# A change to a kernel

A Trainium2 kernel in raw Bass. Each change is traced through the code before it is run; then its result is given, and at the end why.

## The inputs

From the reference program:

~~~python
kernel_name = 'mk_prb_d2_jaxref_r8_d4ea92'
~~~

The reference program's inputs, by name, type and shape:

~~~text
L0_attn_hidden_states: float32 [1, 1024, 512]
L0_attn_up_w: float32 [128, 512]
L0_attn_gate_w: float32 [128, 512]
L0_attn_local_point: float32 [128]
L0_attn_local_approx_output: float32 [512, 128]
L0_attn_fuse_weight: float32 [512, 128, 6]
L0_attn_discount_factor: float32 [6]
L0_attn_ffn_gate_w: float32 [1248, 512]
L0_attn_ffn_up_w: float32 [1248, 512]
L0_attn_ffn_down_w: float32 [512, 1248]
L0_ffn_W_base: float32 [512, 512]
L0_ffn_b_base: float32 [512]
L0_ffn_W_router: float32 [8, 512]
L0_ffn_b_router: float32 [8]
L0_ffn_lora_A: float32 [8, 512, 16]
L0_ffn_lora_B: float32 [8, 16, 512]
L1_attn_W_in: float32 [2048, 512]
L1_attn_conv_w: float32 [1024, 4]
L1_attn_conv_b: float32 [1024]
L1_attn_W_x: float32 [64, 1024]
L1_attn_W_dt: float32 [1024, 32]
L1_attn_b_dt: float32 [1024]
L1_attn_A_log: float32 [1024, 16]
L1_attn_D: float32 [1024]
L1_attn_W_out: float32 [512, 1024]
L1_ffn_w: float32 [512, 512]
L1_ffn_b: float32 [512]
L1_ffn_lora_a: float32 [512, 16]
L1_ffn_lora_b: float32 [16, 512]
~~~

## The kernel

This version passes the check below. Parts that the changes do not touch are left out, as marked.

~~~python
from contextlib import ExitStack
import concourse.bass as bass
from concourse import mybir
F32 = mybir.dt.float32
ALU = mybir.AluOpType
ACT = mybir.ActivationFunctionType
AX_X = mybir.AxisListType.X
P = 128
T = 1024
TB = 256
NB = T // TB
TC = TB // P
H = 512
KH = H // P
F = 1280
NF = F // P
# ... lines 17 to 20 left out
DI = 1024
NJ = DI // P
NS = 16
NH = NS // 2
NK = 2 * NJ
KC = 4
RT = 32
RX = 16
LORA_SCALE = 2.0
A_LOG_MAX = 80.0
SP_OPS = 10
FLOOR = -40.0
CW = 1024
UPG, BASE, GU, WXP, F1, WO, WX = 0, 1, 3, 13, 14, 16, 20
NCHUNK = 24
RING = 4
C_LORA_A, C_LORA_B, C_LAO, C_FUSE = 0, 512, 1024, 1536
C_ROUTER = C_FUSE + G * H
C_ALOG = C_ROUTER + KH * E
C_LA1 = C_ALOG + NJ * NS
C_VEC = C_LA1 + KH * RX
V_LP, V_B0, V_CW, V_CB, V_BDT, V_D, V_B1 = 0, 1, 5, 37, 45, 53, 61
V_DISC, V_BR = 65, 71
# ... lines 44 to 146 stand in the diff
        def bank(name, shape=(P, 2, TB)):
            return ctx.enter_context(nc.psum_tensor(name, list(shape), F32))
        def sem(name):
            return ctx.enter_context(nc.semaphore(name))
# ... lines 151 to 158 stand in the diff
        cm = sb("cm", [P, G])
        nlp = sb("nlp", [P, 1])
        ones8 = sb("ones8", [P, E])
        cum = sb("cum", [P, TC, E])
        x_sb = sb("x_sb", [P, KH, TB])
        xn0 = sb("xn0", [P, KH, TB])
        sq = sb("sq", [P, KH, TB])
# ... lines 166 to 168 left out
        keep = sb("keep", [P, TB])
        q = sb("q", [P, G, TB])
# ... lines 171 to 185 stand in the diff
        xb = sb("xb", [P, TB])
# ... lines 187 to 193 stand in the diff
        c0 = sb("c0", [P, 2, NH])
        hprev = sb("hprev", [P, NJ, NS])
# ... lines 196 to 204 stand in the diff
        mean_w = cst[:, K_MEAN:K_MEAN + P]
        rms_w = cst[:, K_RMS:K_RMS + P]
        inv_k = cst[:, K_INV:K_INV + E]
        lora_a = resw[:, C_LORA_A:C_LORA_A + KH * P].rearrange("p (k m) -> p k m", k=KH)
        lora_b = resw[:, C_LORA_B:C_LORA_B + H]
        lao = resw[:, C_LAO:C_LAO + H]
        fuse = resw[:, C_FUSE:C_FUSE + G * H].rearrange("p (g m) -> p g m", g=G)
        router = resw[:, C_ROUTER:C_ROUTER + KH * E].rearrange("p (k m) -> p k m", k=KH)
        a_log = resw[:, C_ALOG:C_ALOG + NJ * NS]
# ... lines 214 to 224 stand in the diff
        s_gatew = [sem("s_gatew0"), sem("s_gatew1")]
        s_basew, s_f1w, s_wo = sem("s_basew"), sem("s_f1w"), sem("s_wo")
        s_x = sem("s_x")
        s_mean = [sem("s_mean0"), sem("s_mean1")]
        s_xc = [sem("s_xc0"), sem("s_xc1")]
        s_sq = [sem("s_sq0"), sem("s_sq1")]
        s_var = [sem("s_var0"), sem("s_var1")]
        s_rstd = [sem("s_rstd0"), sem("s_rstd1")]
# ... lines 233 to 235 left out
        s_lora, s_wt, s_hw = sem("s_lora"), sem("s_wt"), sem("s_hw")
        s_gu, s_gcl, s_sig, s_silu, s_h, s_down = (sem("s_gu"), sem("s_gcl"), sem("s_sig"), sem("s_silu"),
                                                  sem("s_h"), sem("s_down"))
        s_acc0, s_x1, s_keepx = sem("s_acc0"), sem("s_x1"), sem("s_keepx")
        s_winx, s_xpad, s_conv, s_csig, s_u, s_halo = (sem("s_winx"), sem("s_xpad"), sem("s_conv"), sem("s_csig"),
                                                       sem("s_u"), sem("s_halo"))
        s_ssm, s_ssq, s_rms, s_rr, s_bct = sem("s_ssm"), sem("s_ssq"), sem("s_rms"), sem("s_rr"), sem("s_bct")
        s_bc, s_bce = sem("s_bc"), sem("s_bce")
# ... lines 244 to 255 stand in the diff
            def ring_used(kind, i, c):
                sem_, n = {UPG: (s_ud, c + 1), BASE: (s_basew, 2 * c + i + 1), GU: (s_gu, NF * c + i + 1),
# ... lines 258 to 267 stand in the diff
                    elif kind == "dg_a":
                        after(sp, s_dg, NJ * c + i - 1)
                        sp.dma_start(gate_sb[:, i % 2, :], gate_w[i]).then_inc(s_gatew[i % 2], 16)
                    else:
                        if len(ahead) >= RING:
                            ring_used(*ahead[-RING])
                        slot = first % RING
# ... lines 275 to 299 stand in the diff
            def norm_sum(l, c, out, src):
                for k in range(KH):
                    m = mm(out, mean_w, src[:, k, :], k == 0, k == KH - 1)
                return m
            def step(s, i, c, t):
                if s in ("mean0", "mean1"):
                    l = int(s[-1])
# ... lines 307 to 316 stand in the diff
                    pe.wait_ge(s_sq[l], c + 1)
                    norm_sum(l, c, small[:, 1, :], sq).then_inc(s_var[l], 1)
                elif s == "router":
# ... lines 320 to 342 left out
                elif s == "gu":
                    if i == 0:
                        pe.wait_ge(s_uds, 3 * c + 3)
# ... lines 346 to 360 stand in the diff
                            for mt in range(KH):
                                m = mm(acc[mt // 2][:, mt % 2, :], w[:, k, mt * P:(mt + 1) * P],
                                       xn0[:, 2 * kk + k, :], kk == 0 and k == 0 and mt % 2 == 0, False)
                        m.then_inc(s_basew, 1)
                elif s == "down":
                    pe.wait_ge(s_h, NF * c + i + 1)
                    pe.wait_ge(s_downw[i % 2], 16 * (NF // 2) * c + 16 * (i // 2 + 1))
# ... lines 368 to 386 left out
                elif s == "winx":
                    pe.wait_ge(s_xn[1], c + 1)
# ... lines 389 to 399 stand in the diff
                    w_x = chunk(t).rearrange("p (k m) -> p k m", k=NJ)
                    for k in range(NJ):
                        pe.wait_ge(s_u, NJ * c + k + 1)
                        m = mm(small[:, 0, :], w_x[:, k, :], u[:, k, :], k == 0, k == NJ - 1)
                    m.then_inc(s_ssm, 1)
                elif s == "rms":
# ... lines 406 to 453 stand in the diff
                            for mt in range(KH):
                                m = mm(acc[mt // 2][:, mt % 2, :], w[:, k, mt * P:(mt + 1) * P],
                                       xn1[:, 2 * kk + k, :], kk == 0 and k == 0 and mt % 2 == 0, False)
# ... lines 457 to 473 stand in the diff
            V.memset(hprev[:, :, :], 0.0).then_inc(s_setup_dve, 1)
            V.memset(dA[:, :, :, 0:1], 0.0).then_inc(s_setup_dve, 1)
            V.memset(ones8[:, :], 1.0).then_inc(s_setup_dve, 1)
            V.memset(xpad[:, :, 0:KC - 1], 0.0).then_inc(s_halo, 1)
            dve.wait_ge(s_res, 16 * NRESDMA)
            V.tensor_scalar(negA[:, :, :].rearrange("p j n -> p (j n)"), a_log, A_LOG_MAX, None,
                            ALU.min).then_inc(s_setup_dve, 1)
            V.tensor_scalar(nlp[:, :], vec(V_LP), -1.0, None, ALU.mult).then_inc(s_setup_dve, 1)
            dve.wait_ge(s_setup_act, 2)
            V.tensor_scalar(negA[:, :, :], negA[:, :, :], -1.0, None, ALU.mult).then_inc(s_setup_dve, 1)
            def step(s, i, c, _n):
                if s in ("mean0", "mean1"):
                    l = int(s[-1])
# ... lines 487 to 492 stand in the diff
                                    ALU.subtract).then_inc(s_xc[l], 1)
                elif s in ("var0", "var1"):
# ... lines 495 to 497 left out
                    V.tensor_tensor(xn[:, :, :], xn[:, :, :], rstd[:, :].unsqueeze(1).to_broadcast([P, KH, TB]),
                                    ALU.mult).then_inc(s_xn[l], 1)
                elif s == "router":
                    dve.wait_ge(s_router, c + 1)
                    at = SP_OPS * c
# ... lines 503 to 525 left out
                elif s == "power":
                    dve.wait_ge(s_uds, 3 * c + 3)
                    V.tensor_scalar(keep[:, :], keep[:, :], THD, None, ALU.is_le).then_inc(s_pow, 1)
                    for g in range(G):
                        if g:
                            dve.wait_ge(s_pow, 9 * c + g + 1)
                        V.tensor_tensor(q[:, g, :], q[:, g - 1, :] if g else up[:, :], delta[:, :],
                                        ALU.mult).then_inc(s_pow, 1)
                    for n, g in enumerate(range(MIN_ORDER, G)):
                        dve.wait_ge(s_pow, 9 * c + 7)
                        V.scalar_tensor_tensor(q[:, g, :], q[:, g, :], cm[:, g:g + 1], keep[:, :], ALU.mult,
                                               ALU.mult).then_inc(s_pow, 1)
                elif s == "experts":
                    dve.wait_ge(s_wt, c + 1)
# ... lines 540 to 551 stand in the diff
                    for mt in range(KH):
                        V.scalar_tensor_tensor(x_sb[:, mt, :], acc[mt // 2][:, mt % 2, :], vec(V_B0 + mt),
                                               x_sb[:, mt, :], ALU.add, ALU.add).then_inc(s_x1, 1)
                elif s == "conv":
                    dve.wait_ge(s_xpad, 4 * c + i + 1)
                    after(dve, s_u, NJ * c + 2 * i - 2 if i > 1 else NJ * c)
                    for tap in range(KC + 1):
                        for d in range(2):
# ... lines 560 to 566 left out
                            elif tap < KC:
                                V.scalar_tensor_tensor(acc_, xpad[:, j, tap:tap + TB], vec(V_CW + KC * j + tap),
                                                       acc_, ALU.mult, ALU.add).then_inc(s_conv, 1)
                            else:
                                V.tensor_scalar(acc_, acc_, FLOOR, None, ALU.max).then_inc(s_conv, 1)
                    if i == 3:
                        V.tensor_copy(xpad[:, :, 0:KC - 1], xpad[:, :, TB:TB + KC - 1]).then_inc(s_halo, 1)
                elif s == "rms":
# ... lines 575 to 587 stand in the diff
                    V.tensor_scalar(ww[:, :], ee[:, :], 1.0, None, ALU.add).then_inc(s_w, 1)
                    dve.wait_ge(s_w, 2 * NJ * c + 2 * i + 1)
                    V.scalar_tensor_tensor(ee[:, :], ww[:, :], -1.0, ee[:, :], ALU.add,
                                           ALU.subtract).then_inc(s_w, 1)
                elif s == "dg_c":
                    dve.wait_ge(s_ln, NJ * c + i + 1)
                    V.scalar_tensor_tensor(xb[:, :], xb[:, :], 0.0, ww[:, :], ALU.max, ALU.add).then_inc(s_m, 1)
                elif s == "mul":
# ... lines 596 to 607 stand in the diff
                    dve.wait_ge(s_c0, NK * c + i + 1)
                    dve.wait_ge(s_mul, NK * c + i + 1)
                    V.tensor_tensor(bs[:, i % 4, :, 0:1], bs[:, i % 4, :, 0:1], c0[:, i % 2, :].unsqueeze(2),
                                    ALU.add).then_inc(s_add0, 1)
                elif s == "scan":
                    dve.wait_ge(s_exp, NK * c + i + 1)
                    dve.wait_ge(s_add0, NK * c + i + 1)
# ... lines 615 to 638 stand in the diff
            act.preload_act_table_set("natural_log_exp_and_others")
            act.wait_ge(s_res, 16 * NRESDMA)
            A(cm[:, :], disc, ACT.Exp, scale=-1.0).then_inc(s_setup_act, 1)
            act.wait_ge(s_setup_dve, 4)
            A(negA[:, :, :], negA[:, :, :], ACT.Exp).then_inc(s_setup_act, 1)
            def sigmoid(out, src, sem_, at):
                A(out, src, ACT.Exp, scale=-1.0).then_inc(sem_, 1)
                act.wait_ge(sem_, at + 1)
                A(out, out, ACT.Ln, bias=1.0).then_inc(sem_, 1)
                act.wait_ge(sem_, at + 2)
# ... lines 649 to 662 stand in the diff
                    act.wait_ge(s_var[l], c + 1)
                    A(rstd[:, :], small[:, 1, :], ACT.Ln, bias=cst[:, K_EPS:K_EPS + 1]).then_inc(s_rstd[l], 1)
                    act.wait_ge(s_rstd[l], 2 * c + 1)
                    A(rstd[:, :], rstd[:, :], ACT.Exp, scale=-0.5).then_inc(s_rstd[l], 1)
                elif s == "updelta":
# ... lines 668 to 671 left out
                    A(delta[:, :], pair[0][:, 1, :], ACT.Identity, bias=nlp[:, :]).then_inc(s_uds, 1)
                    A(keep[:, :], pair[0][:, 1, :], ACT.Abs, bias=nlp[:, :]).then_inc(s_uds, 1)
                elif s == "power":
                    act.wait_ge(s_pow, 9 * c + 7)
                    for g in range(MIN_ORDER):
                        A(q[:, g, :], q[:, g, :], ACT.Copy, scale=cm[:, g:g + 1]).then_inc(s_tay, 1)
                elif s == "experts":
                    act.wait_ge(s_lora, c + 1)
# ... lines 680 to 690 stand in the diff
                        act.wait_ge(s_conv, 40 * c + 10 * i + 9 + d)
                        if j >= 2:
                            act.wait_ge(s_u, NJ * c + j - 1)
                        sigmoid(cs[:, d, :], cv[:, j % 4, :], s_csig, 3 * (NJ * c + j))
                elif s == "wx":
                    act.wait_ge(s_ssm, c + 1)
                    A(ssm, small[:, 0, :], ACT.Copy).then_inc(s_ssq, 1)
                    A(sq[:, 0, :], small[:, 0, :], ACT.Square).then_inc(s_ssq, 1)
                elif s == "rms":
                    act.wait_ge(s_rms, c + 1)
                    A(rr, small[:, 1, :], ACT.Ln, bias=cst[:, K_EPS + 1:K_EPS + 2]).then_inc(s_rr, 1)
# ... lines 702 to 715 stand in the diff
                    A(ee[:, :], ee[:, :], ACT.Exp, scale=-1.0).then_inc(s_e, 1)
# ... lines 717 to 765 stand in the diff
                    pool.wait_ge(s_hprev, NK * c + i + 1)
# ... lines 767 to 773 stand in the diff
    import concourse.bacc as _bacc
# ... lines 775 to 777 left out
    def rows(w, k):
        return w.reshape(k, P, -1).transpose(1, 0, 2).reshape(P, -1)
# ... lines 780 to 786 left out
    down = wide(a[_L0A + "ffn_down_w"], F).T
    base, w1, wo = a[_L0F + "W_base"].T, a[_L1F + "w"].T, a[_L1A + "W_out"].T
    w_in = a[_L1A + "W_in"].T
    chunks = np.zeros((NCHUNK, P, CW), f32)
    chunks[UPG] = rows(np.concatenate([a[_L0A + "up_w"].T, a[_L0A + "gate_w"].T], 1), KH)
# ... lines 792 to 796 left out
    chunks[WXP] = rows(wide(a[_L1A + "W_x"].T, P), NJ)
    for i in range(4):
# ... lines 799 to 805 stand in the diff
    res[:, C_LAO:C_LAO + H] = a[_L0A + "local_approx_output"].T
    res[:, C_FUSE:C_FUSE + G * H] = a[_L0A + "fuse_weight"].transpose(1, 2, 0).reshape(P, G * H)
# ... lines 808 to 820 left out
    cst = np.zeros((P, NCONST), f32)
    cst[:, K_ID:K_ID + P] = np.eye(P)
    cst[:, K_MEAN:K_MEAN + P] = 1.0 / H
    for lo, n in ((0, RT), (RT, NS), (RT + NS, NS)):
        cst[lo:lo + n, K_RMS + lo:K_RMS + lo + n] = 1.0 / n
    cst[:, K_INV:K_INV + E] = 1.0 / np.arange(1, E + 1)
# ... lines 827 to 833 stand in the diff
    args = [nc.dram_tensor(k, w.shape, F32, kind="ExternalInput").ap() for k, w in arrays.items()]
    out = nc.dram_tensor("out_t", (P, KH, T), F32, kind="ExternalOutput").ap()
# ... lines 836 to 839 left out
~~~

## The check

Each version is built for the chip and then run in the instruction-level simulator with its race detector on. The run must end, and the outputs must be finite and agree with the reference within bounds. A version can fail by a data race, a semaphore race, a deadlock, NaN or inf, wrong values, a read of memory that it has not written, or a refusal by the build. The simulator fills memory that was never written with NaN and refuses most reads of bytes that still belong to an earlier tile.

## Change 1, to the kernel above

~~~diff
--- before.py
+++ after.py
@@ -44,103 +44,107 @@
 NRES = C_VEC + V_BR + E
 K_ID, K_MEAN, K_RMS, K_INV, K_EPS = 0, 128, 256, 384, 392
 NCONST = 394
-def scan_order():
+def scan_slots():
     slots = []
     for k in range(NK):
-        j, early, late = k // 2, [], []
-        early.append(("add0", k))
+        j = k // 2
+        early = [("add0", k), ("scan", k)]
         if k % 2 == 0 and j + 1 < NJ:
             early.append(("dg_a", j + 1))
+        if k:
+            early.append(("fold", k - 1))
+        early += [("save", k), ("cmul", k)]
         if k + 1 < NK:
             early += [("exp", k + 1), ("mul", k + 1)]
-        early += [("scan", k), ("cmul", k)]
+        late = []
         if k % 2 == 0 and j + 1 < NJ:
             late += [("dg_b", j + 1), ("dg_c", j + 1)]
+        if k % 2 and k < NK - 3 or k == NK - 4:
+            late += [("skip", jj) for jj in ([j] if k < NK - 4 else [NJ - 2, NJ - 1])]
         if k >= 2:
             late.append(("red", k - 2))
             if k % 2:
                 late.append(("fin", (k - 3) // 2))
         slots.append((early, late))
-    slots.append(([("red", NK - 2), ("red", NK - 1), ("fin", NJ - 1)], []))
     return slots
-def layer0_order():
-    out = [("mean0", 0, 4), ("var0", 0, 4), ("router", 0, 4), ("updelta", 0, 8), ("lora", 0, 4), ("power", 0, 0),
-           ("experts", 0, 2), ("gu", 0, 8), ("base", 0, 16), ("gu", 1, 8), ("hmul", 0, 0)]
+SCAN_END = [("fold", NK - 1), ("red", NK - 2), ("red", NK - 1), ("fin", NJ - 1)]
+OUT_STEPS = [("prev", "wout", i, 8, 0) for i in range(4)] + [("prev", "out", 0, 0, 0), ("prev", "store", 0, 0, 0)]
+FFN1_STEPS = [("", "ffn1a", 0, 4, 0), ("", "ffn1", 0, 20, 0), ("", "keepx", 0, 0, 0)]
+def layer0_steps():
+    out = [("xload", 0, 6), ("mean0", 0, 8), ("var0", 0, 8), ("router", 0, 4), ("updelta", 0, 8), ("lora", 0, 4),
+           ("power", 0, 0), ("gu", 0, 8), ("base", 0, 16), ("experts", 0, 2), ("gu", 1, 8), ("gu", 2, 8), ("hmul", 0, 0)]
     for f in range(NF):
-        out.append(("down", f, 4))
-        if f + 2 < NF:
-            out.append(("gu", f + 2, 8))
+        if f + 3 < NF:
+            out.append(("gu", f + 3, 8))
         if f + 1 < NF:
             out.append(("hmul", f + 1, 0))
-    out += [("taylor", 0, 28), ("loraout", 0, 4), ("x1", 0, 0)]
-    return out
-def phase_a(with_layer0):
-    slots, rest = scan_order(), layer0_order() if with_layer0 else []
-    total, done, out = sum(w for _, _, w in rest) or 1, 0, []
-    for k, (early, late) in enumerate(slots):
-        out += early
-        while rest and (done < total * (k + 1) / NK or k >= NK - 1):
-            s, i, w = rest.pop(0)
-            done += w
-            out.append(("next", s, i))
-        out += late
-    return out
-def pre_order():
-    out = []
+        out.append(("down", f, 4))
+    return [("next",) + s + (0,) for s in out + [("taylor", 0, 28), ("loraout", 0, 4), ("x1", 0, 0)]]
+def pre_steps():
+    out = [("mean1", 0, 6, NK - 4), ("var1", 0, 6, 0)]
     for c in range(4):
-        out.append(("winx", c))
+        out.append(("winx", c, 8, 0))
         if c:
-            out.append(("conv", c - 1))
+            out.append(("conv", c - 1, 0, 0))
         if c > 1:
-            out.append(("csilu", c - 2))
-    out += [("conv", 3), ("csilu", 2), ("csilu", 3), ("wx", 0), ("rms", 0), ("dg_a", 0)]
-    out += [("bc", i) for i in range(4)] + [("dg_b", 0), ("dg_c", 0)] + [("bc", i) for i in range(4, 8)]
-    out += [("keepx", 0)]
-    out += [("exp", 0), ("mul", 0)] + [("bc", i) for i in range(8, 16)]
-    return out
-PROLOGUE = ([("next", s, i) for s, i, _ in layer0_order()] + [("next", "mean1", 0), ("next", "var1", 0)]
-            + [("next",) + s for s in pre_order()])
-OUT_STEPS = [("ffn1a", 0), ("ffn1", 0), ("next", "mean1", 0), ("wout", 0), ("wout", 1), ("next", "var1", 0),
-             ("wout", 2), ("wout", 3), ("out", 0)]
-BODY = ([("next", "xload", 0)] + phase_a(True) + OUT_STEPS + [("next",) + s for s in pre_order()] + [("store", 0)])
-LAST = phase_a(False) + [s for s in OUT_STEPS if s[0] != "next"] + [("store", 0)]
+            out.append(("csilu", c - 2, 0, 0))
+    out += [("conv", 3, 0, 0), ("csilu", 2, 0, 0), ("csilu", 3, 4, 0), ("wx", 0, 8, 0), ("rms", 0, 4, 0)]
+    out += [("dg_a", 0, 2, NK - 1), ("bc", 0, 8, 0), ("dg_b", 0, 0, 0), ("bc", 1, 8, 0), ("dg_c", 0, 0, 0),
+            ("exp", 0, 0, 0), ("mul", 0, 0, 0), ("bc", 2, 8, 0), ("bc", 3, 8, 0)]
+    return [("next",) + s for s in out]
+def spread(steps, total=None):
+    done, out, rest = 0, [], list(steps)
+    total = total or sum(s[3] for s in steps)
+    for k, (early, late) in enumerate(scan_slots()):
+        out += [("",) + s for s in early]
+        while rest and rest[0][4] <= k and (done < total * (k + 1) / NK or k == NK - 1):
+            w = rest.pop(0)
+            done += w[3]
+            out.append(w[:3])
+        out += [("",) + s for s in late]
+    assert not rest
+    return out + [("",) + s for s in SCAN_END]
+PROLOGUE = [s[:3] for s in layer0_steps()[1:] + pre_steps()]
+FIRST = spread(FFN1_STEPS + layer0_steps() + pre_steps())
+BODY = spread(OUT_STEPS + FFN1_STEPS + layer0_steps() + pre_steps())
+LAST = spread(OUT_STEPS + FFN1_STEPS, sum(s[3] for s in OUT_STEPS + FFN1_STEPS + layer0_steps() + pre_steps())) + [("",) + s[1:3] for s in OUT_STEPS]
+WHICH = {"next": 1, "": 0, "prev": -1}
 def streamed(order):
     out = []
-    for s in order:
-        nxt = s[0] == "next"
-        s, i = (s[1:] if nxt else s)[:2]
+    for which, s, i in order:
+        d = WHICH[which]
         if s in ("updelta", "wx"):
-            out.append(({"updelta": UPG, "wx": WXP}[s], 0, nxt))
+            out.append(({"updelta": UPG, "wx": WXP}[s], 0, d))
         elif s in ("base", "ffn1"):
-            out += [({"base": BASE, "ffn1": F1}[s], kk, nxt) for kk in range(2)]
+            out += [({"base": BASE, "ffn1": F1}[s], kk, d) for kk in range(2)]
         elif s in ("gu", "wout", "winx"):
-            out.append(({"gu": GU, "wout": WO, "winx": WX}[s], i, nxt))
+            out.append(({"gu": GU, "wout": WO, "winx": WX}[s], i, d))
         elif s in ("down", "dg_a"):
-            out.append((s, i, nxt))
+            out.append((s, i, d))
     return out
 def in_ring(order):
     return [c for c in streamed(order) if c[0] not in ("down", "dg_a")]
-def run(eng, step):
+def run(eng, stretch):
+    stretch(PROLOGUE, 0, -1, 0)
+    stretch(FIRST, N0, 0, 0)
+    with eng.Fori(1, NB - 1) as b:
+        stretch(BODY, N0 + N1, b, b - 1)
+    stretch(LAST, N0 + N1 + N2 * (NB - 2), NB - 1, 0)
+def stepper(step):
     def stretch(order, first, b, turns):
-        n = first
         for s in order:
-            nxt = s[0] == "next"
-            step(s[-2], s[-1], b + 1 if nxt else b, (n, turns))
-            n += len(in_ring([s]))
-    stretch(PROLOGUE, 0, -1, 0)
-    stretch(BODY, N0, 0, 0)
-    with eng.Fori(1, NB - 1) as b:
-        stretch(BODY, N0, b, b)
-    stretch(LAST, N0 + N1 * (NB - 1), NB - 1, 0)
-N0, N1 = len(in_ring(PROLOGUE)), len(in_ring(BODY))
-assert N1 % RING == 0
+            step(s[1], s[2], b + WHICH[s[0]], (first, turns))
+            first += len(in_ring([s]))
+    return stretch
+N0, N1, N2 = len(in_ring(PROLOGUE)), len(in_ring(FIRST)), len(in_ring(BODY))
+assert N2 % RING == 0 and in_ring(FIRST)[-RING:] == in_ring(BODY)[-RING:]
 def bc_rows(i):
     part, r = i // 4, 2 * (i % 4)
     return (part // 2) * NH + r, part % 2
 def after(eng, sem, n):
     if not isinstance(n, int) or n > 0:
         eng.wait_ge(sem, n)
-def build(nc, xT, chunks, down_w, gate_w, res, wdt, lb1, consts, outT):
+def build(nc, xT, chunks, down_w, gate_w, res, lb1, consts, outT):
     with ExitStack() as ctx:
         def sb(name, shape):
             return ctx.enter_context(nc.sbuf_tensor(name, shape, F32))
@@ -151,8 +155,7 @@
         ring = sb("ring", [P, RING, CW])
         resw = sb("resw", [P, NRES])
         down_sb = sb("down_sb", [P, 2, H])
-        gate_sb = sb("gate_sb", [P, 2, H])
-        wdt_sb = sb("wdt_sb", [RT, DI])
+        gate_sb = sb("gate_sb", [P, 2, H + P])
         lb1_sb = sb("lb1_sb", [RX, H])
         cst = sb("cst", [P, NCONST])
         negA = sb("negA", [P, NJ, NS])
@@ -171,15 +174,15 @@
         z8 = sb("z8", [P, TC, E])
         zs = sb("zs", [P, TC, E])
         tau = sb("tau", [P, TC])
-        wrep = sb("wrep", [P, TC, P])
         hw = sb("hw", [P, TB])
-        gcl = sb("gcl", [P, 2, TB])
-        sig = sb("sig", [P, 2, TB])
+        gcl = sb("gcl", [P, 3, TB])
+        sig = sb("sig", [P, 3, TB])
         h = sb("h", [P, 3, TB])
         xres = sb("xres", [P, KH, TB])
         xn1 = sb("xn1", [P, KH, TB])
         xpad = sb("xpad", [P, NJ, TB + KC - 1])
         u = sb("u", [P, NJ, TB])
+        z = sb("z", [P, NJ, TB])
         bct = sb("bct", [P, TB])
         Bb = sb("Bb", [P, NS, TB])
         Cb = sb("Cb", [P, NS, TB])
@@ -187,7 +190,7 @@
         ee = sb("ee", [P, TB])
         ww = sb("ww", [P, TB])
         gs = sb("gs", [P, TB])
-        gg = sb("gg", [P, 3, TB])
+        gg = sb("gg", [P, 4, TB])
         dt = sb("dt", [P, 2, TB])
         du = sb("du", [P, 2, TB])
         e0 = sb("e0", [P, 2, NS])
@@ -196,9 +199,10 @@
         dA = sb("dA", [P, 2, NH, TB])
         bs = sb("bs", [P, 4, NH, TB])
         fa = sb("fa", [P, TB])
-        ha = sb("ha", [RX, TB])
+        wrep = sig[:, 2, :].rearrange("p (a b) -> p a b", a=TC)
         cv, cs = q[:, 0:4, :], sig
         ssm, rr = h[:, 0, :], h[:, 1, :]
+        ha = hw[0:RX, :]
         def vec(i, rows=P):
             return resw[0:rows, C_VEC + i:C_VEC + i + 1]
         ident = cst[:, K_ID:K_ID + P]
@@ -214,11 +218,11 @@
         la1 = resw[:, C_LA1:C_LA1 + KH * RX].rearrange("p (k m) -> p k m", k=KH)
         disc = resw[:, C_VEC + V_DISC:C_VEC + V_DISC + G]
         b_router = resw[:, C_VEC + V_BR:C_VEC + V_BR + E]
-        pair = [bank("pair0"), bank("pair1")]
+        pair = [bank("pair0"), bank("pair1"), bank("pair2")]
         acc = [bank("acc0"), bank("acc1")]
         ybank = bank("ybank")
         small = bank("small")
-        side = [bank("side0"), bank("side1")]
+        side = bank("side")
         s_res, s_setup_act, s_setup_dve = sem("s_res"), sem("s_setup_act"), sem("s_setup_dve")
         s_chunk = [sem(f"s_chunk{i}") for i in range(RING)]
         s_downw = [sem("s_downw0"), sem("s_downw1")]
@@ -244,12 +248,12 @@
         s_dg, s_xb, s_gcg, s_e, s_w, s_ln, s_m = (sem("s_dg"), sem("s_xb"), sem("s_gcg"), sem("s_e"), sem("s_w"),
                                                   sem("s_ln"), sem("s_m"))
         s_dt, s_du, s_gsig, s_gg = sem("s_dt"), sem("s_du"), sem("s_gsig"), sem("s_gg")
-        s_e0, s_exp, s_c0, s_mul, s_add0, s_scan, s_hprev, s_cmul, s_red, s_fa, s_z = (
+        s_e0, s_exp, s_c0, s_mul, s_add0, s_scan, s_hprev, s_cmul, s_fold, s_skip, s_red, s_fa, s_z = (
             sem("s_e0"), sem("s_exp"), sem("s_c0"), sem("s_mul"), sem("s_add0"), sem("s_scan"), sem("s_hprev"),
-            sem("s_cmul"), sem("s_red"), sem("s_fa"), sem("s_z"))
-        s_ffn1a, s_ha, s_ffn1, s_acc1, s_out, s_store = (sem("s_ffn1a"), sem("s_ha"), sem("s_ffn1"), sem("s_acc1"),
-                                                         sem("s_out"), sem("s_store"))
-        NRESDMA = 4
+            sem("s_cmul"), sem("s_fold"), sem("s_skip"), sem("s_red"), sem("s_fa"), sem("s_z"))
+        s_ffn1a, s_ha, s_ffn1, s_out, s_store = (sem("s_ffn1a"), sem("s_ha"), sem("s_ffn1"), sem("s_out"),
+                                                 sem("s_store"))
+        NRESDMA = 3
         block = ctx.enter_context(nc.Block())
         @block.sync
         def _(sp):
@@ -258,10 +262,10 @@
                            WXP: (s_ssm, c + 1), F1: (s_f1w, 2 * c + i + 1), WO: (s_wo, 4 * c + i + 1),
                            WX: (s_winx, 4 * c + i + 1)}[kind]
                 sp.wait_ge(sem_, n)
-            def load(order, first, b, before):
+            def loads(order, first, b, before):
                 ahead = list(before)
-                for kind, i, nxt in streamed(order):
-                    c = b + 1 if nxt else b
+                for kind, i, d in streamed(order):
+                    c = b + d
                     if kind == "down":
                         after(sp, s_down, NF * c + i - 1)
                         sp.dma_start(down_sb[:, i % 2, :], down_w[i]).then_inc(s_downw[i % 2], 16)
@@ -275,25 +279,21 @@
                         sp.dma_start(ring[:, slot, :], chunks[kind + i]).then_inc(s_chunk[slot], 16)
                         ahead.append((kind, i, c))
                         first += 1
-            def tail(order, b):
-                return [(kind, i, b + 1 if nxt else b) for kind, i, nxt in in_ring(order)][-RING:]
+            def stretch(order, first, b, _turns):
+                before = {id(PROLOGUE): [], id(FIRST): PROLOGUE}.get(id(order), BODY)
+                loads(order, first, b, [(kind, i, b - 1 + d) for kind, i, d in in_ring(before)][-RING:])
             sp.dma_start(x_sb[:, :, :], xT[:, :, 0:TB]).then_inc(s_x, 16)
             sp.dma_start(cst[:, :], consts).then_inc(s_res, 16)
             sp.dma_start(resw[:, :], res).then_inc(s_res, 16)
-            sp.dma_start(wdt_sb[:, :], wdt).then_inc(s_res, 16)
             sp.dma_start(lb1_sb[:, :], lb1).then_inc(s_res, 16)
-            load(PROLOGUE, 0, -1, [])
-            load(BODY, N0, 0, tail(BODY, -1))
-            with sp.Fori(1, NB - 1) as b:
-                load(BODY, N0, b, tail(BODY, b - 1))
-            load(LAST, N0 + N1 * (NB - 1), NB - 1, tail(BODY, NB - 2))
+            run(sp, stretch)
             sp.wait_ge(s_store, 16 * NB)
         @block.tensor
         def _(pe):
             pe.wait_ge(s_res, 16 * NRESDMA)
             def chunk(n, more=0):
                 at = n[0] + more
-                pe.wait_ge(s_chunk[at % RING], 16 * (at // RING + 1) + 16 * (N1 // RING) * n[1])
+                pe.wait_ge(s_chunk[at % RING], 16 * (at // RING + 1) + 16 * (N2 // RING) * n[1])
                 return ring[:, at % RING, :]
             def mm(out, w, x, start, stop):
                 return nc.tensor.matmul(out, w, x, start=start, stop=stop, skip_group_check=True)
@@ -307,10 +307,9 @@
                     src = x_sb
                     if l == 0:
                         pe.wait_ge(s_x, 16 * c + 16)
-                        after(pe, s_bct, c)
+                        after(pe, s_ha, c)
                     else:
                         pe.wait_ge(s_x1, KH * c + KH)
-                        after(pe, s_ha, c)
                     norm_sum(l, c, small[:, 0, :], src).then_inc(s_mean[l], 1)
                 elif s in ("var0", "var1"):
                     l = int(s[-1])
@@ -346,15 +345,15 @@
                     elif i == 1:
                         pe.wait_ge(s_hw, c + 1)
                     else:
-                        pe.wait_ge(s_h, NF * c + i - 1)
+                        after(pe, s_h, NF * c + i - 2 if i > 2 else NF * c)
                     w = chunk(t).rearrange("p (k m) -> p k m", k=KH)
                     for half in range(2):
                         for k in range(KH):
-                            m = mm(pair[i % 2][:, half, :], w[:, k, half * P:(half + 1) * P], xn0[:, k, :],
+                            m = mm(pair[i % 3][:, half, :], w[:, k, half * P:(half + 1) * P], xn0[:, k, :],
                                    k == 0, k == KH - 1)
                     m.then_inc(s_gu, 1)
                 elif s == "base":
-                    after(pe, s_out, KH * c - KH)
+                    after(pe, s_keepx, KH * c)
                     for kk in range(2):
                         w = chunk(t, kk).rearrange("p (k m) -> p k m", k=2)
                         for k in range(2):
@@ -389,11 +388,11 @@
                     if i >= 2:
                         pe.wait_ge(s_xpad, 4 * c + i - 1)
                     else:
-                        after(pe, s_gcg, NJ * c)
+                        pe.wait_ge(s_h, NF * c + NF)
                     w = chunk(t).rearrange("p (k m) -> p k m", k=KH)
                     for half in range(2):
                         for k in range(KH):
-                            m = mm(side[i % 2][:, half, :], w[:, k, half * P:(half + 1) * P], xn1[:, k, :],
+                            m = mm(pair[i % 2][:, half, :], w[:, k, half * P:(half + 1) * P], xn1[:, k, :],
                                    k == 0, k == KH - 1)
                     m.then_inc(s_winx, 1)
                 elif s == "wx":
@@ -406,48 +405,43 @@
                     pe.wait_ge(s_ssq, 2 * c + 2)
                     mm(small[:, 1, :], rms_w, sq[:, 0, :], True, True).then_inc(s_rms, 1)
                 elif s == "bc":
-                    if i < 2:
-                        pe.wait_ge(s_h, NF * c + NF)
-                        pe.wait_ge(s_bct, c + 1)
-                    else:
-                        pe.wait_ge(s_bce, NK * c + i - 1)
-                    for half in range(2):
-                        n, which = bc_rows(i)
-                        row = RT + NS * which + n + half
-                        m = mm(pair[i % 2][:, half, :], cst[:, K_ID + row:K_ID + row + 1].to_broadcast([P, P]),
-                               bct[:, :], True, True)
-                    m.then_inc(s_bc, 1)
+                    for r in range(4 * i, 4 * i + 4):
+                        if r < 2:
+                            pe.wait_ge(s_bct, c + 1)
+                            pe.wait_ge(s_xpad, 4 * c + 4)
+                        else:
+                            pe.wait_ge(s_bce, NK * c + r - 1)
+                        for half in range(2):
+                            n, which = bc_rows(r)
+                            row = RT + NS * which + n + half
+                            m = mm(pair[r % 2][:, half, :],
+                                   cst[:, K_ID + row:K_ID + row + 1].to_broadcast([P, P]), bct[:, :], True, True)
+                        m.then_inc(s_bc, 1)
                 elif s == "dg_a":
                     pe.wait_ge(s_bct, c + 1)
-                    if i < 2:
-                        pe.wait_ge(s_xpad, 4 * c + 4)
-                    else:
-                        pe.wait_ge(s_gcg, NJ * c + i - 1)
-                        pe.wait_ge(s_xb, NJ * c + i - 1)
-                    mm(side[i % 2][:, 0, :], wdt_sb[:, i * P:(i + 1) * P], bct[0:RT, :], True, True)
+                    after(pe, s_gcg, NJ * c + i)
+                    after(pe, s_xb, NJ * c + i)
                     pe.wait_ge(s_gatew[i % 2], 16 * (NJ // 2) * c + 16 * (i // 2 + 1))
+                    mm(side[:, 0, :], gate_sb[0:RT, i % 2, H:H + P], bct[0:RT, :], True, True)
                     for k in range(KH):
-                        m = mm(side[i % 2][:, 1, :], gate_sb[:, i % 2, k * P:(k + 1) * P], xn1[:, k, :],
+                        m = mm(side[:, 1, :], gate_sb[:, i % 2, k * P:(k + 1) * P], xn1[:, k, :],
                                k == 0, k == KH - 1)
                     m.then_inc(s_dg, 1)
                 elif s == "red":
                     j, hn = i // 2, i % 2
-                    pe.wait_ge(s_cmul, NK * c + i + 1)
+                    pe.wait_ge(s_fold, NK * c + i + 1)
                     if hn == 0:
                         after(pe, s_fa, NJ * c + j)
-                    for n in range(NH):
+                    for n in range(NH // 2):
                         m = mm(ybank[:, 0, :], ident, bs[:, i % 4, n, :], hn == 0 and n == 0,
-                               hn == 1 and n == NH - 1)
+                               hn == 1 and n == NH // 2 - 1)
                     m.then_inc(s_red, 1)
                 elif s == "ffn1a":
                     for k in range(KH):
                         m = mm(small[0:RX, 0, :], la1[:, k, :], xn1[:, k, :], k == 0, k == KH - 1)
                     m.then_inc(s_ffn1a, 1)
                 elif s == "ffn1":
-                    if isinstance(c, int) and c == NB - 1:
-                        pe.wait_ge(s_out, KH * c)
-                    else:
-                        pe.wait_ge(s_x1, KH * c + 2 * KH)
+                    after(pe, s_out, KH * c)
                     for kk in range(2):
                         w = chunk(t, kk).rearrange("p (k m) -> p k m", k=2)
                         for k in range(2):
@@ -457,17 +451,21 @@
                         m.then_inc(s_f1w, 1)
                     pe.wait_ge(s_ha, c + 1)
                     for mt in range(KH):
-                        m = mm(acc[mt // 2][:, mt % 2, :], lb1_sb[:, mt * P:(mt + 1) * P], ha[:, :], False, False)
+                        m = mm(acc[mt // 2][:, mt % 2, :], lb1_sb[:, mt * P:(mt + 1) * P], ha, False, True)
                     m.then_inc(s_ffn1, 1)
                 elif s == "wout":
+                    if isinstance(c, int) and c == NB - 1:
+                        pe.wait_ge(s_keepx, KH * c + KH)
+                    else:
+                        pe.wait_ge(s_x1, KH * c + 2 * KH)
                     pe.wait_ge(s_z, NJ * c + 2 * i + 2)
                     w = chunk(t).rearrange("p (k m) -> p k m", k=2)
                     for k in range(2):
                         for mt in range(KH):
-                            m = mm(acc[mt // 2][:, mt % 2, :], w[:, k, mt * P:(mt + 1) * P], u[:, 2 * i + k, :],
-                                   False, i == 3 and k == 1)
+                            m = mm(acc[mt // 2][:, mt % 2, :], w[:, k, mt * P:(mt + 1) * P], z[:, 2 * i + k, :],
+                                   i == 0 and k == 0 and mt % 2 == 0, i == 3 and k == 1)
                     m.then_inc(s_wo, 1)
-            run(pe, step)
+            run(pe, stepper(step))
         @block.vector
         def _(dve):
             V = nc.vector
@@ -487,6 +485,7 @@
                     xn = (xn0, xn1)[l]
                     dve.wait_ge(s_mean[l], c + 1)
                     if l == 1:
+                        after(dve, s_dg, NJ * c)
                         after(dve, s_ffn1, c)
                     V.tensor_tensor(xn[:, :, :], x_sb[:, :, :],
                                     small[:, 0, :].unsqueeze(1).to_broadcast([P, KH, TB]),
@@ -540,12 +539,12 @@
                     V.tensor_tensor(hw[:, :], pair[1][:, 1, :], hw[:, :], ALU.mult).then_inc(s_hw, 1)
                 elif s == "gu":
                     dve.wait_ge(s_gu, NF * c + i + 1)
-                    after(dve, s_h, NF * c + i - 1 if i > 1 else NF * c)
-                    V.tensor_scalar(gcl[:, i % 2, :], pair[i % 2][:, 0, :], FLOOR, None, ALU.max).then_inc(s_gcl, 1)
+                    after(dve, s_h, NF * c + i - 2 if i > 2 else NF * c)
+                    V.tensor_scalar(gcl[:, i % 3, :], pair[i % 3][:, 0, :], FLOOR, None, ALU.max).then_inc(s_gcl, 1)
                 elif s == "hmul":
                     dve.wait_ge(s_silu, NF * c + i + 1)
                     after(dve, s_down, NF * c + i - 2 if i > 2 else NF * c)
-                    V.tensor_tensor(h[:, i % 3, :], gcl[:, i % 2, :], pair[i % 2][:, 1, :],
+                    V.tensor_tensor(h[:, i % 3, :], gcl[:, i % 3, :], pair[i % 3][:, 1, :],
                                     ALU.mult).then_inc(s_h, 1)
                 elif s == "x1":
                     dve.wait_ge(s_acc0, c + 1)
@@ -575,13 +574,16 @@
                     dve.wait_ge(s_rr, 2 * c + 2)
                     V.tensor_tensor(bct[:, :], ssm, rr, ALU.mult).then_inc(s_bct, 1)
                 elif s == "keepx":
-                    after(dve, s_store, 16 * c)
-                    V.tensor_copy(xres[:, :, :], x_sb[:, :, :]).then_inc(s_keepx, 1)
+                    dve.wait_ge(s_ffn1, c + 1)
+                    after(dve, s_out, KH * c)
+                    for mt in range(KH):
+                        V.scalar_tensor_tensor(xres[:, mt, :], acc[mt // 2][:, mt % 2, :], vec(V_B1 + mt),
+                                               x_sb[:, mt, :], ALU.add, ALU.add).then_inc(s_keepx, 1)
                 elif s == "dg_a":
                     dve.wait_ge(s_dg, NJ * c + i + 1)
                     dve.wait_ge(s_xb, NJ * c + i + 1)
-                    after(dve, s_z, NJ * c + i - 2 if i > 2 else NJ * c)
-                    V.tensor_scalar(gg[:, i % 3, :], side[i % 2][:, 1, :], FLOOR, None, ALU.max).then_inc(s_gcg, 1)
+                    after(dve, s_z, NJ * c + i - 3)
+                    V.tensor_scalar(gg[:, i % 4, :], side[:, 1, :], FLOOR, None, ALU.max).then_inc(s_gcg, 1)
                 elif s == "dg_b":
                     dve.wait_ge(s_e, 2 * NJ * c + 2 * i + 2)
                     after(dve, s_m, NJ * c + i)
@@ -596,12 +598,12 @@
                     j, hn = i // 2, i % 2
                     dve.wait_ge(s_du, NJ * c + j + 1)
                     dve.wait_ge(s_bce, NK * c + 8 * hn + 4)
-                    after(dve, s_red, NK * c + i - 3 if i > 3 else NK * c)
+                    after(dve, s_red, NK * c + i - 3)
                     V.tensor_tensor(bs[:, i % 4, :, :], Bb[:, hn * NH:hn * NH + NH, :],
                                     du[:, j % 2, :].unsqueeze(1).to_broadcast([P, NH, TB]),
                                     ALU.mult).then_inc(s_mul, 1)
                     dve.wait_ge(s_e0, NJ * c + j + 1)
-                    after(dve, s_hprev, NK * c)
+                    after(dve, s_hprev, NK * c + i)
                     V.tensor_tensor(c0[:, i % 2, :], e0[:, j % 2, hn * NH:hn * NH + NH],
                                     hprev[:, j, hn * NH:hn * NH + NH], ALU.mult).then_inc(s_c0, 1)
                 elif s == "add0":
@@ -615,24 +617,30 @@
                     flat = bs[:, i % 4, :, :].rearrange("p n t -> p (n t)")
                     V.tensor_tensor_scan(flat, dA[:, i % 2, :, :].rearrange("p n t -> p (n t)"), flat, 0.0, ALU.mult,
                                          ALU.add).then_inc(s_scan, 1)
+                elif s == "save":
                     dve.wait_ge(s_scan, NK * c + i + 1)
                     V.tensor_copy(hprev[:, i // 2, (i % 2) * NH:(i % 2) * NH + NH].unsqueeze(2),
                                   bs[:, i % 4, :, TB - 1:TB]).then_inc(s_hprev, 1)
+                elif s == "fold":
+                    dve.wait_ge(s_cmul, NK * c + i + 1)
+                    half = NH // 2
+                    V.tensor_tensor(bs[:, i % 4, 0:half, :], bs[:, i % 4, 0:half, :], bs[:, i % 4, half:, :],
+                                    ALU.add).then_inc(s_fold, 1)
                 elif s == "fin":
                     dve.wait_ge(s_red, NK * c + 2 * i + 2)
                     after(dve, s_z, NJ * c + i)
-                    V.scalar_tensor_tensor(fa[:, :], u[:, i, :], vec(V_D + i), ybank[:, 0, :], ALU.mult,
-                                           ALU.add).then_inc(s_fa, 1)
+                    dve.wait_ge(s_skip, NJ * c + i + 1)
+                    V.tensor_tensor(fa[:, :], z[:, i, :], ybank[:, 0, :], ALU.add).then_inc(s_fa, 1)
                     dve.wait_ge(s_fa, NJ * c + i + 1)
                     dve.wait_ge(s_gg, NJ * c + i + 1)
-                    V.tensor_tensor(u[:, i, :], fa[:, :], gg[:, i % 3, :], ALU.mult).then_inc(s_z, 1)
+                    V.tensor_tensor(z[:, i, :], fa[:, :], gg[:, i % 4, :], ALU.mult).then_inc(s_z, 1)
                 elif s == "out":
                     dve.wait_ge(s_wo, 4 * c + 4)
-                    dve.wait_ge(s_keepx, c + 1)
+                    dve.wait_ge(s_keepx, KH * c + KH)
                     for mt in range(KH):
-                        V.scalar_tensor_tensor(xres[:, mt, :], acc[mt // 2][:, mt % 2, :], vec(V_B1 + mt),
-                                               xres[:, mt, :], ALU.add, ALU.add).then_inc(s_out, 1)
-            run(dve, step)
+                        V.tensor_tensor(sq[:, mt, :], acc[mt // 2][:, mt % 2, :], xres[:, mt, :],
+                                        ALU.add).then_inc(s_out, 1)
+            run(dve, stepper(step))
         @block.scalar
         def _(act):
             A = nc.scalar.activation
@@ -649,14 +657,16 @@
                 A(out, out, ACT.Exp, scale=-1.0).then_inc(sem_, 1)
             def step(s, i, c, _n):
                 if s == "xload":
-                    act.wait_ge(s_keepx, c)
+                    act.wait_ge(s_keepx, KH * c)
                     act.dma_start(x_sb[:, :, :], xT[:, :, bass.ds(c * TB, TB)]).then_inc(s_x, 16)
                 elif s == "store":
                     act.wait_ge(s_out, KH * c + KH)
-                    act.dma_start(outT[:, :, bass.ds(c * TB, TB)], xres[:, :, :]).then_inc(s_store, 16)
+                    act.dma_start(outT[:, :, bass.ds(c * TB, TB)], sq[:, :, :]).then_inc(s_store, 16)
                 elif s in ("mean0", "mean1"):
                     l = int(s[-1])
                     act.wait_ge(s_xc[l], c + 1)
+                    if l == 0:
+                        after(act, s_store, 16 * c - 16)
                     A(sq[:, :, :], (xn0, xn1)[l][:, :, :], ACT.Square).then_inc(s_sq[l], 1)
                 elif s in ("var0", "var1"):
                     l = int(s[-1])
@@ -680,11 +690,11 @@
                     A(hw[:, :], pair[1][:, 0, :], ACT.Copy).then_inc(s_wt, 1)
                 elif s == "gu":
                     act.wait_ge(s_gcl, NF * c + i + 1)
-                    sigmoid(sig[:, i % 2, :], gcl[:, i % 2, :], s_sig, 3 * (NF * c + i))
+                    sigmoid(sig[:, i % 3, :], gcl[:, i % 3, :], s_sig, 3 * (NF * c + i))
                 elif s == "winx":
                     act.wait_ge(s_winx, 4 * c + i + 1)
                     act.wait_ge(s_halo, c + 1)
-                    A(xpad[:, 2 * i:2 * i + 2, KC - 1:], side[i % 2][:, :, :], ACT.Copy).then_inc(s_xpad, 1)
+                    A(xpad[:, 2 * i:2 * i + 2, KC - 1:], pair[i % 2][:, :, :], ACT.Copy).then_inc(s_xpad, 1)
                 elif s == "csilu":
                     for d in range(2):
                         j = 2 * i + d
@@ -702,14 +712,15 @@
                     act.wait_ge(s_rr, 2 * c + 1)
                     A(rr, rr, ACT.Exp, scale=-0.5).then_inc(s_rr, 1)
                 elif s == "bc":
-                    n, which = bc_rows(i)
-                    act.wait_ge(s_bc, NK * c + i + 1)
-                    after(act, s_cmul if which else s_mul, NK * c)
-                    A((Cb if which else Bb)[:, n:n + 2, :], pair[i % 2][:, :, :], ACT.Copy).then_inc(s_bce, 1)
+                    for r in range(4 * i, 4 * i + 4):
+                        n, which = bc_rows(r)
+                        act.wait_ge(s_bc, NK * c + r + 1)
+                        after(act, s_cmul if which else s_mul, NK * c - 1 + i // 2)
+                        A((Cb if which else Bb)[:, n:n + 2, :], pair[r % 2][:, :, :], ACT.Copy).then_inc(s_bce, 1)
                 elif s == "dg_a":
                     act.wait_ge(s_dg, NJ * c + i + 1)
                     after(act, s_dt, NJ * c + i)
-                    A(xb[:, :], side[i % 2][:, 0, :], ACT.Identity, bias=vec(V_BDT + i)).then_inc(s_xb, 1)
+                    A(xb[:, :], side[:, 0, :], ACT.Identity, bias=vec(V_BDT + i)).then_inc(s_xb, 1)
                     act.wait_ge(s_xb, NJ * c + i + 1)
                     A(ee[:, :], xb[:, :], ACT.Abs).then_inc(s_e, 1)
                     act.wait_ge(s_e, 2 * NJ * c + 2 * i + 1)
@@ -717,49 +728,52 @@
                 elif s == "dg_b":
                     act.wait_ge(s_gcg, NJ * c + i + 1)
                     after(act, s_gg, NJ * c + i)
-                    sigmoid(gs[:, :], gg[:, i % 3, :], s_gsig, 3 * (NJ * c + i))
+                    sigmoid(gs[:, :], gg[:, i % 4, :], s_gsig, 3 * (NJ * c + i))
                 elif s == "dg_c":
                     act.wait_ge(s_w, 2 * NJ * c + 2 * i + 2)
                     A(ww[:, :], ww[:, :], ACT.Ln).then_inc(s_ln, 1)
+                elif s == "skip":
+                    after(act, s_wo, 4 * c)
+                    A(z[:, i, :], u[:, i, :], ACT.Copy, scale=vec(V_D + i)).then_inc(s_skip, 1)
                 elif s == "exp":
                     j, hn = i // 2, i % 2
                     act.wait_ge(s_dt, NJ * c + j + 1)
                     act.wait_ge(s_setup_dve, 6)
                     if hn == 0:
-                        after(act, s_c0, NK * c + 2 * j - 2 if j > 1 else NK * c)
+                        after(act, s_c0, NK * c + 2 * j - 2)
                         A(e0[:, j % 2, :], negA[:, j, :], ACT.Exp, scale=dt[:, j % 2, 0:1]).then_inc(s_e0, 1)
-                    after(act, s_scan, NK * c + i - 1 if i > 1 else NK * c)
+                    after(act, s_scan, NK * c + i - 1)
                     for n in range(NH):
                         m = A(dA[:, i % 2, n, 1:TB], dt[:, j % 2, 1:TB], ACT.Exp,
                               scale=negA[:, j, hn * NH + n:hn * NH + n + 1])
                     m.then_inc(s_exp, 1)
                 elif s == "ffn1a":
                     act.wait_ge(s_ffn1a, c + 1)
-                    A(ha[:, :], small[0:RX, 0, :], ACT.Copy, scale=LORA_SCALE).then_inc(s_ha, 1)
-            run(act, step)
+                    A(ha, small[0:RX, 0, :], ACT.Copy, scale=LORA_SCALE).then_inc(s_ha, 1)
+            run(act, stepper(step))
         @block.gpsimd
         def _(pool):
             TT = nc.gpsimd.tensor_tensor
             def step(s, i, c, _n):
                 if s == "gu":
                     pool.wait_ge(s_sig, 3 * (NF * c + i) + 3)
-                    TT(gcl[:, i % 2, :], gcl[:, i % 2, :], sig[:, i % 2, :], ALU.mult).then_inc(s_silu, 1)
+                    TT(gcl[:, i % 3, :], gcl[:, i % 3, :], sig[:, i % 3, :], ALU.mult).then_inc(s_silu, 1)
                 elif s == "csilu":
-                    after(pool, s_z, NJ * c)
-                    after(pool, s_wo, 4 * c)
+                    after(pool, s_skip, NJ * c)
+                    after(pool, s_du, NJ * c)
                     for d in range(2):
                         j = 2 * i + d
                         pool.wait_ge(s_csig, 3 * (NJ * c + j) + 3)
                         TT(u[:, j, :], cv[:, j % 4, :], cs[:, d, :], ALU.mult).then_inc(s_u, 1)
                 elif s == "dg_b":
                     pool.wait_ge(s_gsig, 3 * (NJ * c + i) + 3)
-                    TT(gg[:, i % 3, :], gg[:, i % 3, :], gs[:, :], ALU.mult).then_inc(s_gg, 1)
+                    TT(gg[:, i % 4, :], gg[:, i % 4, :], gs[:, :], ALU.mult).then_inc(s_gg, 1)
                 elif s == "dg_c":
                     pool.wait_ge(s_m, NJ * c + i + 1)
-                    after(pool, s_exp, NK * c + 2 * i - 2 if i > 1 else NK * c)
+                    after(pool, s_exp, NK * c + 2 * i - 2)
                     TT(dt[:, i % 2, :], xb[:, :], ee[:, :], ALU.subtract).then_inc(s_dt, 1)
                     pool.wait_ge(s_dt, NJ * c + i + 1)
-                    after(pool, s_mul, NK * c + 2 * i - 2 if i > 1 else NK * c)
+                    after(pool, s_mul, NK * c + 2 * i - 2)
                     TT(du[:, i % 2, :], dt[:, i % 2, :], u[:, i, :], ALU.mult).then_inc(s_du, 1)
                 elif s == "cmul":
                     j, hn = i // 2, i % 2
@@ -767,7 +781,7 @@
                     pool.wait_ge(s_bce, NK * c + 8 * hn + 8)
                     TT(bs[:, i % 4, :, :], bs[:, i % 4, :, :], Cb[:, hn * NH:hn * NH + NH, :],
                        ALU.mult).then_inc(s_cmul, 1)
-            run(pool, step)
+            run(pool, stepper(step))
 _L0A, _L0F, _L1A, _L1F = "L0_attn_", "L0_ffn_", "L1_attn_", "L1_ffn_"
 def kernel(**inputs):
     import numpy as np
@@ -799,7 +813,10 @@
         chunks[WO + i] = rows(wo[2 * P * i:2 * P * (i + 1)], 2)
         chunks[WX + i] = rows(w_in[:, 2 * P * i:2 * P * (i + 1)], KH)
     down_w = down.reshape(NF, P, H)
-    gate_w = np.stack([rows(w_in[:, DI + P * j:DI + P * (j + 1)], KH) for j in range(NJ)])
+    gate_w = np.zeros((NJ, P, H + P), f32)
+    for j in range(NJ):
+        gate_w[j, :, :H] = rows(w_in[:, DI + P * j:DI + P * (j + 1)], KH)
+        gate_w[j, :RT, H:] = a[_L1A + "W_dt"][P * j:P * (j + 1)].T
     res = np.zeros((P, NRES), f32)
     res[:, C_LORA_A:C_LORA_A + KH * P] = rows(a[_L0F + "lora_A"].transpose(1, 0, 2).reshape(H, P), KH)
     res[:, C_LORA_B:C_LORA_B + H] = a[_L0F + "lora_B"].reshape(P, H)
@@ -827,7 +844,7 @@
     cst[:, K_EPS], cst[:, K_EPS + 1] = 1e-5, 1e-6
     arrays = {
         "x_t": rows(a[_L0A + "hidden_states"][0].T, KH).reshape(P, KH, T), "chunks": chunks, "down_w": down_w,
-        "gate_w": gate_w, "res": res, "wdt": a[_L1A + "W_dt"].T, "lb1": a[_L1F + "lora_b"], "consts": cst,
+        "gate_w": gate_w, "res": res, "lb1": a[_L1F + "lora_b"], "consts": cst,
     }
     arrays = {k: np.ascontiguousarray(w) for k, w in arrays.items()}
     nc = _bacc.Bacc("TRN2", target_bir_lowering=False, num_devices=1)
~~~

### Trace

1. The diff in order.
- Schedule: `scan_order` becomes `scan_slots`, with new steps `fold`, `save` and `skip`. `spread` builds FIRST, BODY and LAST, and output steps of block b-1 run inside block b (`prev`).
- `wdt_sb` is folded into `gate_sb` columns H..H+P.
- `gcl` and `sig` grow to 3 slots and `gg` to 4. `z` is new. `wrep` aliases `sig[:, 2]` and `ha` aliases `hw[0:RX]`.
- PSUM: `pair` has three banks and `side` one. `s_fold` and `s_skip` are new, `s_acc1` goes, `NRESDMA` becomes 3.
- Sync uses `stretch`; `chunk` counts with N2.
- PE: waits change in mean0/1, gu, base, winx, bc, dg_a, red, ffn1 and wout.
- DVE: `keepx` adds acc, bias and x into `xres`; `out` now writes `sq`.
- ACT: `store` reads `sq`, and mean0 waits `s_store`; `skip` writes `z`.
- Pool: csilu waits `s_skip` and `s_du`. Host: `gate_w` carries W_dt.

2. PSUM and SBUF. Banks: pair 3, acc 2, ybank, small, side = 8, each 2 x 256 x 4 = 2048 bytes. SBUF grows by gate 1024, gcl 1024, sig 1024, z 8192, gg 1024 and loses wdt 4096, wrep 1024, ha 1024: net 6144 bytes. The power counts give G = 6, and K_INV gives E = 8.
- ring 16384, resw 4911 x 4 = 19644, down 4096, gate 5120, lb1 2048, cst 1576, negA 512: 49380.
- x_sb, xn0, sq 12288; rstd, up, delta (taken as the three left-out lines) 3072; keep 1024; q 6144: 71908.
- hw 1024, gcl, sig, h 9216, xres, xn1 8192, xpad 8288, u and z 16384, bct 1024: 116036.
- Bb, Cb 32768, four temporaries 4096, gg 4096, dt and du 4096, e0/c0/hprev 704, dA 16384, bs 32768, fa 1024: 211972. Small tiles add about 260, giving 212232.
- The Trainium skill's SBUF page gives about 208 KiB usable, 212992 bytes. It fits by under 1 KiB.

3. Ring counts. PROLOGUE has 1+2+10+4+1 = 18, FIRST adds ffn1's two for 20, BODY adds wout's four for 24. N2 % 4 = 0, and both tails are winx1, winx2, winx3, wx. BODY starts at index 38, with 6 loads per slot per turn; turns = b-1 gives 0 and 1 for b = 1, 2. LAST starts at 38+48 = 86. The `before` list uses b-1, which matches each preceding stretch. The counts agree.

4. Can `csilu` of the next block land ahead of `skip` 6, 7 or `dg_c` 7 (late part of slot 12)? Pool waits `s_skip` NJ*c and `s_du` NJ*c, so that would hang.
- BODY weights: 32 + 24 + 208 + 94 = 358. Before mean1 264 is done, and mean1 is gated to slot 12. Limit at slot 12 is 290.9: mean1 270, var1 276, winx0 284, winx1 292, stop.
- FIRST totals 326 with limit 264.9: 232, 238, 244, 252, 260, conv0, winx2 268, stop.
- csilu0 therefore falls in slot 13 in both. `dg_a` 7 is early in slot 12, so mean1's `s_dg` wait is also on an earlier step. No cycle here.

5. Scan rings.
- mul i waits `s_red` for i-3: bs[0] of the next block needs 13 reds, and red 12 is late in slot 14, before mul 0 in slot 15.
- exp i waits scans up to i-2. gg slot i%4 waits `s_z` i-3, which is fin i-4. At next-block i = 0 that is NJ*c-3, fin 4.
- cmul i waits on the saved state; fold waits `s_cmul`, red waits `s_fold` and sums four of eight rows, the other four having been added in. Closed.
- bc step 0 overwrites B half 0 after 15 muls (mul 14 last reads it); step 2 needs 16. The `cmul` case matches.

6. z and u. `skip` waits `s_wo` 4*c, all wout of block c-1. In BODY wout 0 to 2 fall in slot 0 and wout3 in slot 1's middle, before skip 0 in slot 1's late part. fin reads z after `s_skip`, and csilu rewrites u only after skip and du. Safe.

7. Shared PSUM.
- winx on pair[0/1] waits `s_h` NF*c+NF; bc then waits `s_xpad` 4*c+4. gu i uses pair[i%3] after hmul i-3.
- dg_a on the one `side` bank waits both readers, and DVE's read waits `s_xb`, so ACT and DVE do not meet in the bank.
- acc: ffn1 waits out of block b-1, base waits `s_keepx`, wout waits x1 of the next block, or `s_keepx` in the final trip. FIRST's ffn1 is covered by PE's earlier mean1 wait on `s_x1`. `start` falls on mt%2 == 0 only, so the other half overwrites cleared bits.

8. Aliases. ACT writes `ha` after `s_ffn1a`, when PE has passed mean1's wait on `s_x1`, behind the layer-0 accumulation. The next `hw` write follows xload's `s_keepx`, hence ffn1. `wrep` in sig slot 2 is overwritten by gu 2 after experts; the lines that read wrep are left out, and no printed line contradicts that order. W_dt: rows 0:RT of the gate slot are loaded before the `s_gatew` wait that now precedes the matmul.

9. `sq` as the output staging buffer. Writers: ACT Square in mean0, mean1, wx; DVE `out`. Readers: PE and the store DMA. Does each new writer wait for the store?
- BODY b: out(b-1), then store(b-1), then mean0 of block c = b+1 with `after(act, s_store, 16 * c - 16)`, i.e. 16*b, covering stores 0..b-1. Later Squares are behind it on ACT.
- out(b) in body b+1 comes after rms of that block: DVE waited `s_rr`, which follows ACT's mean0 wait. Ordered.

10. LAST, b = 3. The spread holds `prev` out(2) and store(2), then ffn1 and keepx, with no `next` steps, so no mean0 runs and nothing waits `s_store`. After the scan, the tail runs wout and out with c = 3.
- out(3) waits `dve.wait_ge(s_wo, 4 * c + 4)` and `dve.wait_ge(s_keepx, KH * c + KH)`, then writes `sq[:, mt, :]`.
- store(2) reads `sq[:, :, :]` and signals only `s_store`, to 48.

11. Can another path carry store(2)'s completion to DVE? keepx lost its `after(dve, s_store, 16 * c)` and now waits `s_ffn1` and `s_out`. wout waits `s_keepx` and `s_z`. ACT's skip waits `s_wo`, exp waits `s_dt` and `s_scan`. The only other wait is `sp.wait_ge(s_store, 16 * NB)` at the end, after store(3). ACT issuing the DMA early does not order its read: by the DMA page of the Trainium skill, the completion semaphore is the ordering an author has. So out(3) writes sq unordered with store(2)'s read. Most of a scan separates them in time, so values would likely still be right, but no dependency exists.

12. Weighing. Space, ring counts, slot cycles and bank sharing close on the printed lines. The missing edge is present on every schedule: DVE's last `out` against the DMA read of `sq` for block 2. Forecast: the race detector reports it, unless it judges only by overlap in time.

Verdict before the run: it fails with a data race (chance of passing: 21 in 100).

### Result

The version failed with a data race.

~~~text
RaceCondition: Single-core race (core 0)
WRITE(sq) without proper synchronization with prior op READ(sq) that updates s_store to 48, but this WRITE only waited on s_store >= 32. The prior op is SDMA packets on HWDGE queue of Activation (qActDynamicHW) engines 0,1,2,3,4,5,6,7,8,9,10,11,12,13,14,15 (#5 on engine 0).
Prior Instruction I-6186 : ACT DMACopy wait:S[s_out]>=12 out=[dt.float32@out_t_set+512:[[1024, 512], [1, 1], [1, 256]]] in=[dt.float32@sq_set:[[1024, 128], [256, 4], [1, 256]]] queue=qActDynamicHW mode=Copy oob_is_err=True cce_op=AluOpType.bypass single_packet=False ant_dge_precooked=False  update:S[s_store]+=16
Current Instruction I-4492 : DVE TensorTensor wait:S[s_keepx]>=16 out=[dt.float32@sq_set:[[1024, 128], [1, 256]]] in=[dt.float32@acc0_set:[[512, 128], [1, 256]], dt.float32@xres_set:[[1024, 128], [1, 256]]] op=AluOpType.add  update:S[s_out]++1
~~~

## Trying a fix

Steps 10 and 11 found this. I-6186 is store(2): it waits `s_out` 12 and raises `s_store` to 48. I-4492 is out(3), waiting `s_keepx` 16. Its inherited 32 comes from mean0 of block 3. The wait goes to DVE, the engine that rewrites `sq`.

~~~diff
--- before.py
+++ after.py
@@ -637,4 +637,5 @@
                 elif s == "out":
                     dve.wait_ge(s_wo, 4 * c + 4)
+                    after(dve, s_store, 16 * c)
                     dve.wait_ge(s_keepx, KH * c + KH)
                     for mt in range(KH):
~~~

At c = 3 the wait is 48, the full count of stores 0 to 2; inside the loop it is 0 and 16. Each awaited store needs only earlier outputs, so no cycle forms. Store(c) is issued after out(c) has raised `s_out`, so its increment is ordered after the new wait. No space or ring count changes. The remaining risk is a second race, around the new aliases or in left-out lines, that this message hid. Chance of passing: 85 in 100.

The patched version passed the check.

The run confirms that the added wait closes the reported race and that no second fault shows in the simulator; the patched version was not run on a chip. The patch cures the fault: in the loop and at out(2) in LAST its counts, 0, 16 and 32, were already covered by mean0, so it gives up only the overlap of store(2) with the final out. Restoring the wait in `keepx` would also serve, but in every block after the first it would make that step wait for the store issued shortly before it.

## Why change 1 failed

The deciding rule is the Trainium skill's, on DMA engines: the completion semaphore is the ordering an author has, so the missing edge is real on a chip too. Before the change the store read `xres`, and `keepx`, the first step to rewrite it in each block, the last included, waited for the earlier stores. In LAST, ffn1, keepx and most of the scan lie between store(2) and out(3), but that distance is not a dependency; no run on a chip is shown.

The trace in hindsight. The cause was reached, in steps 10 and 11, which hold. The message adds the inherited value, 32, which agrees with step 9's formula at c = 3.

Recounted: 212232 bytes, 18, 20 and 24 ring loads, weights 358 and 326, limits 290.9 and 264.9, 13 reds before the next block's mul 0.

Step 2 took three left-out tiles as `rstd`, `up` and `delta`; step 8 left the readers of `wrep` open. Step 11's remark that the values would likely still be right is a guess about time; that most of a scan lies between the two accesses is true of the printed order.

The pass of the patched version, which differs by one wait, settles that the buffers fit and, in the simulator, that the slots do not deadlock and the `wrep` alias does not race.

To carry over. When a staging buffer's reuse wait is moved into a step that belongs to the next block, check the final stretch, where that step no longer runs, and count which stores the last such wait that did run covers.
